# Node chain phase: the value projection and final-node output leave PSUM through the scalar engine, and the two score matmul streams are interleaved half step by half step

A Trainium2 kernel in raw Bass, reviewed for correctness before it was run.

## The reference

~~~python
import numpy as np
import jax
import jax.numpy as jnp
def _softmax(x, axis=-1):
    return jax.nn.softmax(x, axis=axis)
def _gelu(x):
    return jax.nn.gelu(x, approximate=True)
def _silu(x):
    return jax.nn.silu(x)
def _sigmoid(x):
    return jax.nn.sigmoid(x)
def _layernorm(x, axis=-1, eps=1e-05):
    m = jnp.mean(x, axis=axis, keepdims=True)
    v = jnp.var(x, axis=axis, keepdims=True)
    return (x - m) / jnp.sqrt(v + eps)
def _scatter_add(tgt, idx, src, axis=0):
    return tgt.at[idx].add(src)
def _segment_sum(src, seg, n):
    return jax.ops.segment_sum(src, seg, n)
kernel_name = 'mk_adaln_d1_jaxref_r8_1a29f8'
def setup_inputs(seed: int=0):
    np.random.seed(seed)
    _w = jnp.asarray
    def _L0_attn_setup():
        import jax, jax.numpy as jnp
        import numpy as np
        B, T, D, H, FFN = (2, 256, 128, 16, 512)
        K = D // H
        EPS = 1e-06
        LN_EPS = 1e-05
        LAM_MIN = 1e-08
        def _ln(x, w, b):
            m = x.mean(-1, keepdims=True)
            v = ((x - m) ** 2).mean(-1, keepdims=True)
            return (x - m) * jax.lax.rsqrt(v + LN_EPS) * w + b
        def _lion(phi_q, phi_k, v, lam):
            b, h, t, kk = phi_q.shape
            kv = v.shape[-1]
            to_t = lambda a: a.transpose(2, 0, 1, 3)
            qt, kt, vt, lt = (to_t(phi_q), to_t(phi_k), to_t(v), to_t(lam))
            S0 = jnp.zeros((b, h, kk, kv), phi_q.dtype)
            def fwd(S, inp):
                q_t, k_t, v_t, l_t = inp
                S = S * l_t[..., None] + k_t[..., None] * v_t[..., None, :]
                return (S, jnp.einsum('bhk,bhkv->bhv', q_t, S))
            _, out_f = jax.lax.scan(fwd, S0, (qt, kt, vt, lt))
            q_shift = jnp.concatenate([qt[:1], qt[:-1]], axis=0)
            def bwd(R, inp):
                qs_t, k_t, v_t, l_t = inp
                R = l_t[..., None] * (k_t[..., None] * v_t[..., None, :] + R)
                return (R, jnp.einsum('bhk,bhkv->bhv', qs_t, R))
            _, out_b = jax.lax.scan(bwd, S0, (q_shift, kt, vt, lt), reverse=True)
            out_b = jnp.concatenate([out_b[1:], jnp.zeros_like(out_b[:1])], axis=0)
            return (out_f + out_b).transpose(1, 2, 0, 3)
        key = jax.random.key(seed)
        ks = jax.random.split(key, 12)
        s = 0.02
        w = lambda k, shp: jax.random.normal(k, shp, jnp.float32) * s
        return {'x': jax.random.normal(ks[0], (B, T, D), jnp.float32), 'q_w': w(ks[1], (D, D)), 'q_b': jnp.zeros((D,), jnp.float32), 'k_w': w(ks[2], (D, D)), 'k_b': jnp.zeros((D,), jnp.float32), 'v_w': w(ks[3], (D, D)), 'v_b': jnp.zeros((D,), jnp.float32), 'o_w': w(ks[4], (D, D)), 'o_b': jnp.zeros((D,), jnp.float32), 'ln1_w': jnp.ones((D,), jnp.float32), 'ln1_b': jnp.zeros((D,), jnp.float32), 'ln2_w': jnp.ones((D,), jnp.float32), 'ln2_b': jnp.zeros((D,), jnp.float32), 'dec_w': w(ks[5], (D, H)), 'dec_b': jnp.full((H,), 5.0, jnp.float32), 'f1_w': w(ks[6], (D, FFN)), 'f1_b': jnp.zeros((FFN,), jnp.float32), 'f2_w': w(ks[7], (FFN, D)), 'f2_b': jnp.zeros((D,), jnp.float32)}
    _L0_attn_in = _L0_attn_setup()
    def _L0_ffn_setup():
        import jax, jax.numpy as jnp
        import numpy as np
        NUM_NOD = 6
        MAX_PREV = 5
        NUM_EDGE = 20
        D = 128
        H = 8
        LN_EPS = 1e-06
        def _layernorm(x, g, b):
            mu = jnp.mean(x, axis=-1, keepdims=True)
            var = jnp.mean(jnp.square(x - mu), axis=-1, keepdims=True)
            return (x - mu) * jax.lax.rsqrt(var + LN_EPS) * g + b
        def _mha(q, k, v, wq, wk, wv, wo):
            B, S, d = q.shape
            dh = d // H
            qh = (q @ wq).reshape(B, S, H, dh)
            kh = (k @ wk).reshape(B, S, H, dh)
            vh = (v @ wv).reshape(B, S, H, dh)
            scores = jnp.einsum('bqhd,bkhd->bhqk', qh, kh) / jnp.sqrt(jnp.asarray(dh, q.dtype))
            attn = jax.nn.softmax(scores, axis=-1)
            ctx = jnp.einsum('bhqk,bkhd->bqhd', attn, vh).reshape(B, S, d)
            return ctx @ wo
        key = jax.random.key(seed)
        ks = jax.random.split(key, 12)
        B, S = (8, 128)
        scale = 1.0 / np.sqrt(D)
        return {'inputs': jax.random.normal(ks[0], (B, S, D), jnp.float32), 'ew': jax.random.uniform(ks[1], (NUM_NOD, 3), jnp.float32), 'act_w': jax.random.uniform(ks[2], (NUM_NOD,), jnp.float32), 'We': jax.random.normal(ks[3], (NUM_EDGE, D, D), jnp.float32) * scale, 'be': jnp.zeros((NUM_EDGE, D), jnp.float32), 'Wq': jax.random.normal(ks[4], (NUM_NOD, D, D), jnp.float32) * scale, 'Wk': jax.random.normal(ks[5], (NUM_NOD, D, D), jnp.float32) * scale, 'Wv': jax.random.normal(ks[6], (NUM_NOD, D, D), jnp.float32) * scale, 'Wo': jax.random.normal(ks[7], (NUM_NOD, D, D), jnp.float32) * scale, 'ln_g': jnp.ones((D,), jnp.float32), 'ln_b': jnp.zeros((D,), jnp.float32)}
    _L0_ffn_in = _L0_ffn_setup()
    _L0_c = _w((lambda *s: np.random.randn(*s).astype(np.float32) * 0.05)(16, 128))
    _L0_wmod = _w((lambda *s: np.random.randn(*s).astype(np.float32) * 0.05)(128, 6 * 128) * 128 ** (-0.5))
    _d = {'L0_attn_x': _L0_attn_in['x'], 'L0_attn_q_w': _L0_attn_in['q_w'], 'L0_attn_q_b': _L0_attn_in['q_b'], 'L0_attn_k_w': _L0_attn_in['k_w'], 'L0_attn_k_b': _L0_attn_in['k_b'], 'L0_attn_v_w': _L0_attn_in['v_w'], 'L0_attn_v_b': _L0_attn_in['v_b'], 'L0_attn_o_w': _L0_attn_in['o_w'], 'L0_attn_o_b': _L0_attn_in['o_b'], 'L0_attn_ln1_w': _L0_attn_in['ln1_w'], 'L0_attn_ln1_b': _L0_attn_in['ln1_b'], 'L0_attn_ln2_w': _L0_attn_in['ln2_w'], 'L0_attn_ln2_b': _L0_attn_in['ln2_b'], 'L0_attn_dec_w': _L0_attn_in['dec_w'], 'L0_attn_dec_b': _L0_attn_in['dec_b'], 'L0_attn_f1_w': _L0_attn_in['f1_w'], 'L0_attn_f1_b': _L0_attn_in['f1_b'], 'L0_attn_f2_w': _L0_attn_in['f2_w'], 'L0_attn_f2_b': _L0_attn_in['f2_b'], 'L0_ffn_ew': _L0_ffn_in['ew'], 'L0_ffn_act_w': _L0_ffn_in['act_w'], 'L0_ffn_We': _L0_ffn_in['We'], 'L0_ffn_be': _L0_ffn_in['be'], 'L0_ffn_Wq': _L0_ffn_in['Wq'], 'L0_ffn_Wk': _L0_ffn_in['Wk'], 'L0_ffn_Wv': _L0_ffn_in['Wv'], 'L0_ffn_Wo': _L0_ffn_in['Wo'], 'L0_ffn_ln_g': _L0_ffn_in['ln_g'], 'L0_ffn_ln_b': _L0_ffn_in['ln_b'], 'L0_c': _L0_c, 'L0_wmod': _L0_wmod}
    _x0 = _d['L0_attn_x']
    _d['L0_attn_x'] = jax.random.normal(jax.random.fold_in(jax.random.key(seed), 1), (16, 512, 128), dtype=_x0.dtype)
    del _x0
    return _d
def reference(L0_attn_x, L0_attn_q_w, L0_attn_q_b, L0_attn_k_w, L0_attn_k_b, L0_attn_v_w, L0_attn_v_b, L0_attn_o_w, L0_attn_o_b, L0_attn_ln1_w, L0_attn_ln1_b, L0_attn_ln2_w, L0_attn_ln2_b, L0_attn_dec_w, L0_attn_dec_b, L0_attn_f1_w, L0_attn_f1_b, L0_attn_f2_w, L0_attn_f2_b, L0_ffn_ew, L0_ffn_act_w, L0_ffn_We, L0_ffn_be, L0_ffn_Wq, L0_ffn_Wk, L0_ffn_Wv, L0_ffn_Wo, L0_ffn_ln_g, L0_ffn_ln_b, L0_c, L0_wmod):
    def _L0_attn_ref(x, q_w, q_b, k_w, k_b, v_w, v_b, o_w, o_b, ln1_w, ln1_b, ln2_w, ln2_b, dec_w, dec_b, f1_w, f1_b, f2_w, f2_b):
        import jax, jax.numpy as jnp
        import numpy as np
        B, T, D, H, FFN = (2, 256, 128, 16, 512)
        K = D // H
        EPS = 1e-06
        LN_EPS = 1e-05
        LAM_MIN = 1e-08
        def _ln(x, w, b):
            m = x.mean(-1, keepdims=True)
            v = ((x - m) ** 2).mean(-1, keepdims=True)
            return (x - m) * jax.lax.rsqrt(v + LN_EPS) * w + b
        def _lion(phi_q, phi_k, v, lam):
            b, h, t, kk = phi_q.shape
            kv = v.shape[-1]
            to_t = lambda a: a.transpose(2, 0, 1, 3)
            qt, kt, vt, lt = (to_t(phi_q), to_t(phi_k), to_t(v), to_t(lam))
            S0 = jnp.zeros((b, h, kk, kv), phi_q.dtype)
            def fwd(S, inp):
                q_t, k_t, v_t, l_t = inp
                S = S * l_t[..., None] + k_t[..., None] * v_t[..., None, :]
                return (S, jnp.einsum('bhk,bhkv->bhv', q_t, S))
            _, out_f = jax.lax.scan(fwd, S0, (qt, kt, vt, lt))
            q_shift = jnp.concatenate([qt[:1], qt[:-1]], axis=0)
            def bwd(R, inp):
                qs_t, k_t, v_t, l_t = inp
                R = l_t[..., None] * (k_t[..., None] * v_t[..., None, :] + R)
                return (R, jnp.einsum('bhk,bhkv->bhv', qs_t, R))
            _, out_b = jax.lax.scan(bwd, S0, (q_shift, kt, vt, lt), reverse=True)
            out_b = jnp.concatenate([out_b[1:], jnp.zeros_like(out_b[:1])], axis=0)
            return (out_f + out_b).transpose(1, 2, 0, 3)
        bb, tt, dd = x.shape
        residual = x
        x_n = _ln(x, ln1_w, ln1_b)
        split = lambda y: y.reshape(bb, tt, H, K).transpose(0, 2, 1, 3)
        q = split(x_n @ q_w + q_b)
        k = split(x_n @ k_w + k_b)
        v = split(x_n @ v_w + v_b)
        phi_q = jax.nn.elu(q) + 1.0
        phi_k = jax.nn.elu(k) + 1.0
        lam = jax.nn.sigmoid(x_n @ dec_w + dec_b)
        lam = jnp.maximum(lam, LAM_MIN).transpose(0, 2, 1)
        lam = jnp.broadcast_to(lam[..., None], (bb, H, tt, K))
        v_ext = jnp.concatenate([v, jnp.ones((bb, H, tt, 1), v.dtype)], axis=-1)
        out = _lion(phi_q, phi_k, v_ext, lam)
        num, den = (out[..., :K], jnp.maximum(out[..., K:], EPS))
        attn = (num / den).transpose(0, 2, 1, 3).reshape(bb, tt, dd)
        x = residual + (attn @ o_w + o_b)
        x2 = _ln(x, ln2_w, ln2_b)
        h = jax.nn.gelu(x2 @ f1_w + f1_b, approximate=False)
        return x + (h @ f2_w + f2_b)
    def _L0_ffn_ref(inputs, ew, act_w, We, be, Wq, Wk, Wv, Wo, ln_g, ln_b):
        import jax, jax.numpy as jnp
        import numpy as np
        NUM_NOD = 6
        MAX_PREV = 5
        NUM_EDGE = 20
        D = 128
        H = 8
        LN_EPS = 1e-06
        def _layernorm(x, g, b):
            mu = jnp.mean(x, axis=-1, keepdims=True)
            var = jnp.mean(jnp.square(x - mu), axis=-1, keepdims=True)
            return (x - mu) * jax.lax.rsqrt(var + LN_EPS) * g + b
        def _mha(q, k, v, wq, wk, wv, wo):
            B, S, d = q.shape
            dh = d // H
            qh = (q @ wq).reshape(B, S, H, dh)
            kh = (k @ wk).reshape(B, S, H, dh)
            vh = (v @ wv).reshape(B, S, H, dh)
            scores = jnp.einsum('bqhd,bkhd->bhqk', qh, kh) / jnp.sqrt(jnp.asarray(dh, q.dtype))
            attn = jax.nn.softmax(scores, axis=-1)
            ctx = jnp.einsum('bhqk,bkhd->bqhd', attn, vh).reshape(B, S, d)
            return ctx @ wo
        nodes = {-1: inputs}
        lind = 0
        for c in range(NUM_NOD):
            nsrc = min(c + 1, MAX_PREV)
            snode = c - nsrc
            eq, ek, ev = (lind + nsrc - 1, lind, lind + nsrc // 2)
            in_q, in_k, in_v = (c - 1, snode, snode + nsrc // 2)
            q = ew[c, 0] * (nodes[in_q] @ We[eq] + be[eq])
            k = ew[c, 1] * (nodes[in_k] @ We[ek] + be[ek])
            v = ew[c, 2] * (nodes[in_v] @ We[ev] + be[ev])
            o = _mha(q, k, v, Wq[c], Wk[c], Wv[c], Wo[c])
            nodes[c] = act_w[c] * o + q
            lind += nsrc
        out = nodes[NUM_NOD - 1]
        return _layernorm(out, ln_g, ln_b)
    x = L0_attn_x
    mod = (_silu(L0_c) @ L0_wmod).reshape(L0_c.shape[0], 6, 1, -1)
    sa, ca, ga, sb, cb, gb = (mod[:, 0], mod[:, 1], mod[:, 2], mod[:, 3], mod[:, 4], mod[:, 5])
    ga = (2 * (ga >= 0) - 1) * jnp.maximum(jnp.abs(ga), 0.25)
    gb = (2 * (gb >= 0) - 1) * jnp.maximum(jnp.abs(gb), 0.25)
    h = _layernorm(x, axis=-1) * (1 + ca) + sa
    x = x + ga * _L0_attn_ref(h, L0_attn_q_w, L0_attn_q_b, L0_attn_k_w, L0_attn_k_b, L0_attn_v_w, L0_attn_v_b, L0_attn_o_w, L0_attn_o_b, L0_attn_ln1_w, L0_attn_ln1_b, L0_attn_ln2_w, L0_attn_ln2_b, L0_attn_dec_w, L0_attn_dec_b, L0_attn_f1_w, L0_attn_f1_b, L0_attn_f2_w, L0_attn_f2_b)
    h = _layernorm(x, axis=-1) * (1 + cb) + sb
    x = x + gb * _L0_ffn_ref(h, L0_ffn_ew, L0_ffn_act_w, L0_ffn_We, L0_ffn_be, L0_ffn_Wq, L0_ffn_Wk, L0_ffn_Wv, L0_ffn_Wo, L0_ffn_ln_g, L0_ffn_ln_b)
    return x
_drawn_inputs = setup_inputs
def setup_inputs(seed=0):
    import zlib
    import numpy as np
    out = dict(_drawn_inputs(seed))
    spreads = {'L0_attn_q_b': (0.0, 2.0),
     'L0_attn_k_b': (0.0, 2.0),
     'L0_attn_v_b': (0.0, 0.8),
     'L0_attn_o_b': (0.0, 0.318),
     'L0_attn_ln1_w': (1.0, 0.6),
     'L0_attn_ln1_b': (0.0, 0.8),
     'L0_attn_ln2_w': (1.0, 0.6),
     'L0_attn_ln2_b': (0.0, 0.8),
     'L0_attn_dec_b': (5.0, 0.6),
     'L0_attn_f1_b': (0.0, 0.8),
     'L0_attn_f2_b': (0.0, 0.337),
     'L0_ffn_be': (0.0, 0.1),
     'L0_ffn_ln_g': (1.0, 0.2),
     'L0_ffn_ln_b': (0.0, 0.361)}
    factors = {'L0_attn_q_w': 8.0,
     'L0_attn_k_w': 8.0,
     'L0_attn_v_w': 8.0,
     'L0_attn_o_w': 8.0,
     'L0_attn_dec_w': 8.0,
     'L0_attn_f1_w': 4.263,
     'L0_attn_f2_w': 3.831,
     'L0_ffn_Wq': 200.0,
     'L0_ffn_Wk': 200.0}
    for name, (base, spread) in spreads.items():
        noise = np.random.default_rng([zlib.crc32(name.encode()), seed]).standard_normal(out[name].shape)
        drawn = base * np.exp(spread * noise) if base else spread * noise
        out[name] = jnp.asarray(drawn.astype(out[name].dtype))
    for name, factor in factors.items():
        out[name] = (out[name] * factor).astype(out[name].dtype)
    return out
~~~

## The kernel before

This version passed the check below.

Parts that the change does not touch are left out, as marked.

~~~python
import numpy as np
import concourse.bass as bass
from concourse import mybir
from contextlib import ExitStack
FP32 = mybir.dt.float32
BF16 = mybir.dt.bfloat16
ALU = mybir.AluOpType
ACT = mybir.ActivationFunctionType
AX = mybir.AxisListType
P = 128
B, T, D = 16, 512, 128
CH = T // P
LH, LK = 16, 8
FFN = 512
FC = FFN // P
LION_EPS, LAM_MIN = 1e-6, 1e-8
LW = 2 * LK
LR = LH // 4
HEADS_FROM, HEAD_TIME = 35, 3.2
DONE = HEADS_FROM + HEAD_TIME * LH
TIMES = DONE + 31
NODES, MAX_PREV = 6, 5
MH, DH = 8, 16
MG = MH // 4
PARTS = 6
SROWS = PARTS * DH
K_PART = (0, 0, 1, 1, 0, 2)
Q_PART = (0, 1, 0, 1, 2, 0)
# ... lines 29 to 35 left out
WIRING = node_inputs()
class Steps:
    def __init__(self, sem, names):
# ... lines 39 to 41 left out
        self.next = [0] * len(sem)
    def sig(self, lane, name):
        assert self.names[self.next[lane]] == name, (self.names[self.next[lane]], name)
        self.next[lane] = (self.next[lane] + 1) % len(self.names)
# ... lines 46 to 53 left out
def modulation_phase(nc, a, mod_rows):
    ctx = ExitStack()
    with ctx:
        def sb(name, shape, dt=FP32):
            return ctx.enter_context(nc.sbuf_tensor("m_" + name, shape, dt))
        def sem(name):
            return ctx.enter_context(nc.semaphore("m_" + name))
# ... lines 61 to 64 left out
        ps = ctx.enter_context(nc.psum_tensor("m_ps", [P, 2, 512], FP32))
# ... lines 66 to 69 left out
        def _(sync):
            sync.dma_start(cT[:], a["c"].rearrange("b d -> d b"), allow_slow_non_contiguous=True).then_inc(loaded, 16)
            sync.dma_start(wmod[:], a["wmod"]).then_inc(loaded, 16)
            sync.wait_ge(dve_done, 11)
            sync.dma_start(mod_rows, mod[:].rearrange("b k n -> b (k n)")).then_inc(stored, 16)
            sync.wait_ge(stored, 16)
        @block.scalar
        def _(ac):
            ac.wait_ge(loaded, 32)
            ac.activation(ex[:], cT[:], ACT.Exp, scale=-1.0).then_inc(exp_done, 1)
        @block.tensor
        def _(pe):
# ... lines 82 to 86 left out
        def _(ve):
            ve.wait_ge(exp_done, 1)
            ve.tensor_scalar(one_ex[:], ex[:], 1.0, None, ALU.add).then_inc(dve_done, 1)
            ve.wait_ge(dve_done, 1)
# ... lines 91 to 105 left out
def decay_attention_phase(nc, a, mod_rows, x_mid):
    ctx = ExitStack()
    with ctx:
        def sb(name, shape, dt=FP32):
            return ctx.enter_context(nc.sbuf_tensor("a_" + name, shape, dt))
        def sems(name):
            return [ctx.enter_context(nc.semaphore(f"a_{name}{p}")) for p in range(2)]
# ... lines 113 to 159 left out
        ps = ctx.enter_context(nc.psum_tensor("a_ps", [P, 8, T], FP32))
# ... lines 161 to 164 left out
        ld_const = ctx.enter_context(nc.semaphore("a_const_loaded"))
        picks_ready = ctx.enter_context(nc.semaphore("a_picks_ready"))
        pads_zero = ctx.enter_context(nc.semaphore("a_pads_zero"))
        x_loaded, x_stored = sems("x_loaded"), sems("x_stored")
        heads, rounds = range(LH), range(LR)
        def norm(tag):
            return [tag + s for s in ("stats", "aggr", "eps", "out")]
        def divided(r):
            return [f"floor{r}", f"inv{r}", f"attn{r}"]
        V = Steps(sems("vector_steps"), norm("ln1") + norm("ln2") + ["tq", "tk", "zb", "vaug", "ll", "ll3", "llrep",
# ... lines 175 to 177 left out
        S = Steps(sems("scalar_steps"), ["xnT", "rq", "rk", "eq", "ek", "ez", "lnz", "e1t", "e2t", "etok"]
                  + sum([([f"un{(i - 5) // 4}"] if i >= 5 and i % 4 == 1 else []) + [f"abs{i}", f"dec{i}"] for i in heads], [])
                  + [f"un{LR - 1}", "attnT", "xn2T"] + [f"gelu{m}" for m in range(FC)])
        G = Steps(sems("gpsimd_steps"), ["ln1rstd", "h1", "h", "ln2rstd", "hob", "phiq", "phik", "qf", "qb"]
                  + [f"sp{i}" for i in range(6)]
                  + ["ln3rstd", "x1f", "gy", "xo"])
        M = Steps(sems("tensor_steps"), ["tr1", "qT", "kT", "dec", "v", "ct", "ce1", "ce2", "tok", "ktok",
# ... lines 185 to 188 left out
        N_CONST = 16 * (14 + 6 + 3 + 1)
# ... lines 190 to 288 left out
        def _(ve):
# ... lines 290 to 321 left out
            def s_vaug(it, p):
                ve.wait_ge(M.sem[p], M.at("v", it))
                ve.tensor_tensor(vaug[p][:, :, 0:LH, 0:LK], bank(p, 0).rearrange("p (c h v) -> p c h v", c=CH, h=LH),
                                 rows[:, 0:1, :].rearrange("p a (h v) -> p a h v", h=LH).broadcast_to([P, CH, LH, LK]), ALU.add).then_inc(V.sig(p, "vaug"), 1)
            def s_ll(it, p):
                ve.wait_ge(S.sem[p], S.at("lnz", it))
# ... lines 328 to 348 left out
            def s_states(it, p):
# ... lines 350 to 353 left out
                ve.wait_ge(M.sem[p], M.at("F01", it))
                ve.tensor_copy(flat(st[p][:, 0]), bank(p, 0)[:, 0:half]).then_inc(V.sig(p, "s1"), 1)
                ve.wait_ge(M.sem[p], M.at("F2G3", it))
                ve.tensor_copy(flat(st[p][:, 5]), bank(p, 1)[:, half:2 * half]).then_inc(V.sig(p, "r2"), 1)
                ve.wait_ge(V.sem[p], V.at("s1", it))
                ve.scalar_tensor_tensor(flat(st[p][:, 1]), flat(st[p][:, 0]), e[1], bank(p, 0)[:, half:2 * half], ALU.mult, ALU.add).then_inc(V.sig(p, "s2"), 1)
                ve.wait_ge(V.sem[p], V.at("s2", it))
                ve.scalar_tensor_tensor(flat(st[p][:, 2]), flat(st[p][:, 1]), e[2], bank(p, 1)[:, 0:half], ALU.mult, ALU.add).then_inc(V.sig(p, "s3"), 1)
                ve.wait_ge(M.sem[p], M.at("G12", it))
                ve.scalar_tensor_tensor(flat(st[p][:, 4]), flat(st[p][:, 5]), e[2], bank(p, 2)[:, half:2 * half], ALU.mult, ALU.add).then_inc(V.sig(p, "r1"), 1)
                ve.wait_ge(V.sem[p], V.at("r1", it))
                ve.scalar_tensor_tensor(flat(st[p][:, 3]), flat(st[p][:, 4]), e[1], bank(p, 2)[:, 0:half], ALU.mult, ALU.add).then_inc(V.sig(p, "r0"), 1)
            def s_mask(i):
                def go(it, p):
# ... lines 368 to 411 left out
        def _(ac):
# ... lines 413 to 444 left out
            def s_un(r):
                def go(it, p):
                    ac.wait_ge(M.sem[p], M.at(f"intra{4 * r + 3}", it))
                    if r:
                        ac.wait_ge(M.sem[p], M.at(f"turn{r - 1}", it))
                    ac.activation(un[p][:], bank(p, 1 + r % 2), ACT.Copy).then_inc(S.sig(p, f"un{r}"), 1)
                return go
            def s_attnT(it, p):
                ac.wait_ge(M.sem[p], M.at("back", it))
                ac.activation(attnT[p][:], bank(p, 3), ACT.Copy).then_inc(S.sig(p, "attnT"), 1)
            def s_xn2T(it, p):
                ac.wait_ge(M.sem[p], M.at("tr2", it))
# ... lines 457 to 467 left out
        def _(pe):
# ... lines 469 to 505 left out
            def s_sums(it, p):
# ... lines 507 to 512 left out
                one(bank(p, 0)[:, 0:half], kf[p], 0)
                one(bank(p, 0)[:, half:2 * half], kf[p], 1).then_inc(M.sig(p, "F01"), 1)
                one(bank(p, 1)[:, 0:half], kf[p], 2)
                one(bank(p, 1)[:, half:2 * half], kb[p], 3).then_inc(M.sig(p, "F2G3"), 1)
                one(bank(p, 2)[:, 0:half], kb[p], 1)
                one(bank(p, 2)[:, half:2 * half], kb[p], 2).then_inc(M.sig(p, "G12"), 1)
            def diff(it, p, i):
                pe.wait_ge(S.sem[p], S.at(f"abs{i - 1}" if i else "etok", it))
# ... lines 521 to 597 left out
class Count:
    AHEAD = 4
# ... lines 600 to 605 left out
def chain_weights(nc, a, w):
    ctx = ExitStack()
    with ctx:
        def sb(name, shape, dt=FP32):
            return ctx.enter_context(nc.sbuf_tensor("w_" + name, shape, dt))
# ... lines 611 to 620 left out
        ps = ctx.enter_context(nc.psum_tensor("w_ps", [P, 8, 512], FP32))
        loaded = ctx.enter_context(nc.semaphore("w_loaded"))
        sem = [[ctx.enter_context(nc.semaphore("w_" + n))] for n in ("tensor_steps", "vector_steps")]
        M = Steps(sem[0], ["turned", "joined", "biases", "bo"])
        V = Steps(sem[1], ["ordered", "turned", "joined", "biases", "wo", "bo"])
# ... lines 626 to 647 left out
        ALL = 16 * (8 + 3 * NODES)
# ... lines 649 to 673 left out
        def _(ve):
            ve.wait_ge(loaded, ALL)
            for c in range(NODES):
                for dst, src in ((w["wq"], edge_q), (wkd, wkv[:, 0])):
                    ins = ve.tensor_copy(dst[:, c, :].rearrange("p (d h) -> p d h", h=MH), src[:, c, :].rearrange("p (h d) -> p d h", h=MH))
            ins.then_inc(V.sig(0, "ordered"), 1)
            ve.wait_ge(M.sem[0], M.at("turned", 0))
# ... lines 681 to 699 left out
LANES = 4
SLOTS = NODES * LANES
TILE = {-1: 0, 0: 1, 1: 2, 2: 3, 3: 4, 4: 0, 5: 2}
RING = 4
PRING = 3
SCALE = DH ** -0.5
def node_chain_phase(nc, a, w, mod_rows, x_mid, out):
    ctx = ExitStack()
    with ctx:
        def sb(name, shape, dt=FP32):
            return ctx.enter_context(nc.sbuf_tensor("b_" + name, shape, dt))
        counts = []
        def count(name, events, slots=SLOTS, by=1):
            counts.append(Count(ctx.enter_context(nc.semaphore("b_" + name)), events, slots, by))
# ... lines 714 to 723 left out
        stats, mv, var, rstd = sb("stats", [P, CH, 6]), sb("mv", [P, CH, 2]), sb("var", [P, CH, 1]), sb("rstd", [P, CH, 1])
        hx = [sb(f"hx{n}", [P, CH, D]) for n in range(2)]
        qf, kf, rest = sb("qf", [P, T]), sb("kf", [P, T]), sb("rest", [P, T])
        qp, kp = ([sb(f"{n}{i}", [P, 3, T], BF16) for i in range(2)] for n in ("qp", "kp"))
        qst, kst = ([sb(f"{n}{i}", [SROWS + 2, MH, T], BF16) for i in range(RING)] for n in ("qst", "kst"))
        vaug = [sb(f"vaug{i}", [P, CH, MH, 2 * DH]) for i in range(RING)]
        mx = [sb(f"mx{i}", [P, MH, CH]) for i in range(2)]
        nm = [sb(f"nm{g}", [P, CH, 2, 4], BF16) for g in range(MG)]
        nrow = [sb(f"nrow{g}", [8, T], BF16) for g in range(MG)]
# ... lines 733 to 736 left out
        ps = ctx.enter_context(nc.psum_tensor("b_ps", [P, 8, T], FP32))
        s1_bank = [ps[:, n, :] for n in range(2)]
        s2_bank = [ps[:, 2 + 2 * n:4 + 2 * n, :] for n in range(2)]
        ctx_bank, misc = ps[:, 6, :], ps[:, 7, :]
        loaded = ctx.enter_context(nc.semaphore("b_const_loaded"))
        ones_ready = ctx.enter_context(nc.semaphore("b_ones_ready"))
        filled = ctx.enter_context(nc.semaphore("b_filled"))
        x_in, x_again, stored = ([count(f"{n}{i}", 1, LANES // 2, by) for i in range(2)]
                                 for n, by in (("x_in", 32), ("x_again", 32), ("stored", 16)))
        h_stats, h_aggr, h_eps, h_out = (count(n, 1, LANES) for n in ("h_stats", "h_aggr", "h_eps", "h_out"))
        h_rstd, h_scaled, h_ready, h_turned, n0_ready = (count(n, 1, LANES) for n in
                                                         ("h_rstd", "h_scaled", "h_ready", "h_turned", "n0_ready"))
        o_turned, o_stats, o_aggr, o_eps, o_norm = (count(n, 1, LANES) for n in ("o_turned", "o_stats", "o_aggr", "o_eps", "o_norm"))
        o_rstd, o_gain, o_scaled, o_ready = (count(n, e, LANES) for n, e in (("o_rstd", 1), ("o_gain", 1), ("o_scaled", 2), ("o_ready", 1)))
        k_raw, q_raw, qq_raw, v_raw = (count(n, 1) for n in ("k_raw", "q_raw", "qq_raw", "v_raw"))
        k_ready, q_ready, qq_ready, v_ready = (count(n, 1) for n in ("k_ready", "q_ready", "qq_ready", "v_ready"))
        k_split, q_split = count("k_split", 4), count("q_split", 4)
        k_stacked, q_stacked = ([count(f"{n}{i}", PARTS, SLOTS // 2, 16) for i in range(2)] for n in ("k_stacked", "q_stacked"))
        s1_done, max_done = count("s1_done", MH * CH), count("max_done", MH * CH)
        max_split, max_turned, max_row = count("max_split", 2 * MG), count("max_turned", MG), count("max_row", MG)
        max_stacked = [count(f"max_stacked{g}", 1, by=16) for g in range(MG)]
        UNITS = MG * CH
        s2_done, exp_done, pv_done = count("s2_done", 2 * UNITS), count("exp_done", 2 * UNITS), count("pv_done", UNITS)
        ctx_out, ctx_turned, den_inv, ctx_norm = (count(n, MG) for n in ("ctx_out", "ctx_turned", "den_inv", "ctx_norm"))
        ctx_back, ctxT_ready, o_raw, node_ready = (count(n, 1) for n in ("ctx_back", "ctxT_ready", "o_raw", "node_ready"))
        N_CONST = 16 * 3
        block = ctx.enter_context(nc.Block())
        def lane(s):
            return s % LANES
        def node_of(s):
            return s // LANES % NODES
        def tile(s, n):
            return node[lane(s)][TILE[n]]
        def last_node(s):
            return node_of(s) == NODES - 1
        def wait_node(eng, it, s, n):
            group = s // SLOTS
            if n < 0:
                eng.wait_ge(n0_ready.sem, n0_ready.at(it, group * LANES + lane(s)))
            else:
                eng.wait_ge(node_ready.sem, node_ready.at(it, group * SLOTS + n * LANES + lane(s)))
        INPUT = SLOTS - LANES - 2
        def run(eng, inputs, time):
# ... lines 780 to 789 left out
        def _(sync):
# ... lines 791 to 795 left out
            def stack(it, s, parts, order, split, dst, done):
                sync.wait_ge(split.sem, split.at(it, s, 3))
                for i, part in enumerate(order):
                    src = parts[s % 2][:, part, :]
                    sync.dma_start(dst[s % RING][i * DH:(i + 1) * DH], src).then_inc(done[s % 2].sem, 16)
            def store_max(it, s, g):
                sync.wait_ge(max_row.sem, max_row.at(it, s, g))
                for_h = qst[s % RING][SROWS:SROWS + 2, 4 * g:4 * g + 4, :]
                sync.dma_start(for_h, nrow[g][:]).then_inc(max_stacked[g].sem, 16)
            def load(it, n):
                b = sync.snap(it * LANES + n) if n >= LANES or not isinstance(it, int) else n
# ... lines 807 to 814 left out
            def store(it, n):
                b = it * LANES + n if isinstance(it, int) else sync.snap(it * LANES + n)
                sync.wait_ge(o_ready.sem, o_ready.at(it, n))
                sync.dma_start(out[bass.ds(b, 1)].rearrange("a (c p) n -> (a p) c n", p=P), hx[n % 2][:]).then_inc(stored[n % 2].sem, 16)
            def time(it, t, valid):
                if INPUT <= t < INPUT + LANES and valid(SLOTS):
# ... lines 821 to 823 left out
                if valid(t + 2):
                    stack(it, t + 2, kp, K_PART, k_split, kst, k_stacked)
                    stack(it, t + 2, qp, Q_PART, q_split, qst, q_stacked)
                if valid(t + 1):
# ... lines 828 to 832 left out
            for n in range(2):
                sync.wait_ge(stored[n].sem, stored[n].at(B // LANES, -1))
        @block.gpsimd
        def _(gp):
# ... lines 837 to 851 left out
            def split(it, s, ready, whole, parts, stacked, done, before):
                gp.wait_ge(ready.sem, ready.at(it, s))
                gp.wait_ge(stacked[s % 2].sem, stacked[s % 2].at(it, (s - 2) // 2, PARTS - 1))
                p = parts[s % 2]
                z = zero[:].broadcast_to([P, T])
# ... lines 857 to 862 left out
                gp.wait_ge(done.sem, done.at(it, s, 2))
                gp.wait_ge(s2_done.sem, s2_done.at(it, s - RING, 2 * UNITS - 1))
                gp.tensor_tensor(p[:, 2, :], rest[:], p[:, 1, :], ALU.subtract).then_inc(done.sem, 1)
            def output(it, s):
                n = lane(s)
                gp.wait_ge(o_eps.sem, o_eps.at(it, n))
                gp.tensor_tensor(rstd[:], var[:], minus_half[:], ALU.pow).then_inc(o_rstd.sem, 1)
                gp.wait_ge(x_again[n % 2].sem, x_again[n % 2].at(it, n // 2))
                gp.wait_ge(o_scaled.sem, o_scaled.at(it, n - 1, 1))
# ... lines 872 to 874 left out
                gp.tensor_tensor(xo[n % 2][:], xo[n % 2][:], gated[:, 1:2, :].broadcast_to(rows), ALU.add).then_inc(o_scaled.sem, 1)
                gp.wait_ge(o_norm.sem, o_norm.at(it, n))
                gp.tensor_tensor(hx[n % 2][:], hx[n % 2][:], gated[:, 0:1, :].broadcast_to(rows), ALU.mult).then_inc(o_scaled.sem, 1)
                gp.wait_ge(o_scaled.sem, o_scaled.at(it, n, 1))
                gp.tensor_tensor(hx[n % 2][:], hx[n % 2][:], xo[n % 2][:], ALU.add).then_inc(o_ready.sem, 1)
            def time(it, t, valid):
                if valid(t + 3):
                    split(it, t + 3, k_ready, kf, kp, k_stacked, k_split, (q_split, t + 2))
                if INPUT <= t < INPUT + LANES and valid(SLOTS):
                    input_norm(it, LANES + t - INPUT)
                if t >= 1 and last_node(t - 1):
                    output(it, t - 1)
                if valid(t + 3):
                    split(it, t + 3, qq_ready, qf, qp, q_stacked, q_split, (k_split, t + 3))
            run(gp, input_norm, time)
        @block.vector
        def _(ve):
            for i in range(RING):
                ins = ve.memset(kst[i][SROWS:SROWS + 2], 1.0)
            ins.then_inc(ones_ready, 1)
            ve.wait_ge(loaded, N_CONST)
            ve.wait_ge(filled, 1)
            def norm(it, n, src, dst, eps, stats_c, aggr_c, eps_c, rstd_c, out_c):
                for c in range(CH):
                    ins = ve.bn_stats(stats[:, c, :], src[:, c, :])
# ... lines 900 to 911 left out
            def input_norm(it, n):
                ve.wait_ge(x_in[n % 2].sem, x_in[n % 2].at(it, n // 2))
                norm(it, n, xi[n % 2], xi[n % 2], 1e-5, h_stats, h_aggr, h_eps, h_rstd, h_out)
            def maxima(it, s, half_step):
                for k in (2 * half_step, 2 * half_step + 1):
                    ve.wait_ge(s1_done.sem, s1_done.at(it, s, k))
                    ve.tensor_reduce(mx[s % 2][:, k // CH, k % CH:k % CH + 1], s1_bank[k % 2], AX.X, ALU.max).then_inc(max_done.sem, 1)
            def split_max(it, s, g):
                ve.wait_ge(max_done.sem, max_done.at(it, s, (4 * g + 4) * CH - 1))
                ve.wait_ge(max_turned.sem, max_turned.at(it, s - 1, g))
                m = mx[s % 2][:, 4 * g:4 * g + 4, :].rearrange("p h c -> p c h")
# ... lines 923 to 925 left out
            def normalise(it, s, g):
                ve.wait_ge(ctx_turned.sem, ctx_turned.at(it, s, g))
                turned = misc.rearrange("p (c h w) -> p (c h) w", c=CH, h=4)
                ve.reciprocal(rden[:].rearrange("p c h w -> p (c h) w"), turned[:, :, DH:DH + 1]).then_inc(den_inv.sem, 1)
                ve.wait_ge(den_inv.sem, den_inv.at(it, s, g))
                if g == 0:
                    ve.wait_ge(ctx_back.sem, ctx_back.at(it, s - 1))
                ve.tensor_tensor(ctxn[:, :, 64 * g:64 * g + 64].rearrange("p c (h d) -> p c h d", h=4),
                                 misc.rearrange("p (c h w) -> p c h w", c=CH, h=4)[:, :, :, 0:DH],
                                 rden[:].broadcast_to([P, CH, 4, DH]), ALU.mult).then_inc(ctx_norm.sem, 1)
            def finish_node(it, s):
                ve.wait_ge(o_raw.sem, o_raw.at(it, s))
                c = node_of(s)
                x = tile(s, c)
                ve.scalar_tensor_tensor(x[:], misc, w["bo"][:, c:c + 1], x[:], ALU.add, ALU.add).then_inc(node_ready.sem, 1)
            def values(it, s):
                ve.wait_ge(v_raw.sem, v_raw.at(it, s))
                ve.wait_ge(pv_done.sem, pv_done.at(it, s - RING, UNITS - 1))
                ve.tensor_copy(vaug[s % RING][:, :, :, 0:DH], misc.rearrange("p (c h d) -> p c h d", c=CH, h=MH)).then_inc(v_ready.sem, 1)
            def output(it, s):
                n = lane(s)
                ve.wait_ge(o_turned.sem, o_turned.at(it, n))
                ve.wait_ge(stored[n % 2].sem, stored[n % 2].at(it, n // 2 - 1))
                norm(it, n, misc.rearrange("p (c n) -> p c n", c=CH), hx[n % 2], 1e-6, o_stats, o_aggr, o_eps, o_rstd, o_norm)
            def time(it, t, valid):
                for hs in range(2 * UNITS):
                    if valid(t + 1):
                        maxima(it, t + 1, hs)
                        if hs == 7:
                            split_max(it, t + 1, 0)
                        if hs == 15:
                            split_max(it, t + 1, 1)
                    if hs == 3 and INPUT <= t < INPUT + LANES and valid(SLOTS):
                        input_norm(it, LANES + t - INPUT)
                    if hs == 4 and t >= 1:
                        normalise(it, t - 1, 1)
                    if hs == 8 and t >= 1:
                        finish_node(it, t - 1)
                    if hs == 11 and t >= 1 and last_node(t - 1):
                        output(it, t - 1)
                    if hs == 13 and valid(t):
                        normalise(it, t, 0)
                    if hs == 14 and valid(t + 3):
                        values(it, t + 3)
            run(ve, input_norm, time)
        @block.scalar
        def _(ac):
            ac.wait_ge(loaded, N_CONST)
            def first_node(it, n):
                ac.wait_ge(h_turned.sem, h_turned.at(it, n))
                ac.activation(node[lane(n)][TILE[-1]][:], misc, ACT.Copy).then_inc(n0_ready.sem, 1)
            def exps(it, s, hs):
                n = UNITS * s + hs // 2
                ac.wait_ge(s2_done.sem, s2_done.at(it, s, hs))
                if hs % 2 == 0:
                    m = n - PRING
                    ac.wait_ge(pv_done.sem, pv_done.at(it, m // UNITS, m % UNITS))
                ac.activation(prob[n % PRING][:, 2 * (hs % 2):2 * (hs % 2) + 2, :], s2_bank[hs % 2], ACT.Exp).then_inc(exp_done.sem, 1)
            def keys(it, s):
                c = node_of(s)
                ac.wait_ge(k_raw.sem, k_raw.at(it, s))
                ac.wait_ge(k_split.sem, k_split.at(it, s - 1, 3))
                ac.activation(kf[:], misc, ACT.Identity, bias=w["bk"][:, c:c + 1]).then_inc(k_ready.sem, 1)
            def node_queries(it, s):
                c = node_of(s)
                ac.wait_ge(q_raw.sem, q_raw.at(it, s))
                ac.activation(tile(s, c)[:], misc, ACT.Identity, bias=w["bq"][:, c:c + 1], scale=w["eq"][:, c:c + 1]).then_inc(q_ready.sem, 1)
            def head_queries(it, s):
                ac.wait_ge(qq_raw.sem, qq_raw.at(it, s))
                ac.wait_ge(q_split.sem, q_split.at(it, s - 1, 3))
                ac.activation(qf[:], misc, ACT.Copy, scale=SCALE).then_inc(qq_ready.sem, 1)
            def max_rows(it, s, g):
                ac.wait_ge(max_turned.sem, max_turned.at(it, s, g))
                ac.wait_ge(max_stacked[g].sem, max_stacked[g].at(it, s - 1))
                ac.activation(nrow[g][:], misc.bitcast(BF16)[0:8, 0:T], ACT.Copy).then_inc(max_row.sem, 1)
            def context(it, s, g):
                ac.wait_ge(pv_done.sem, pv_done.at(it, s, CH * g + CH - 1))
                ac.wait_ge(ctx_turned.sem, ctx_turned.at(it, s - 1, g))
                ac.activation(ctxu[g][:], ctx_bank, ACT.Copy).then_inc(ctx_out.sem, 1)
            def context_back(it, s):
                ac.wait_ge(ctx_back.sem, ctx_back.at(it, s))
                ac.wait_ge(o_raw.sem, o_raw.at(it, s - 1))
                ac.activation(ctxT[:], misc, ACT.Copy).then_inc(ctxT_ready.sem, 1)
            def time(it, t, valid):
                for hs in range(2 * UNITS):
# ... lines 1011 to 1016 left out
                    if hs == 2 and valid(t):
                        max_rows(it, t, 1)
                    if hs == 5 and INPUT + 1 <= t < INPUT + 1 + LANES and valid(SLOTS):
                        first_node(it, LANES + t - INPUT - 1)
                    if hs == 6 and t >= 1:
                        context_back(it, t - 1)
                    if hs == 9 and valid(t):
                        context(it, t, 0)
                    if hs == 9 and valid(t + 1):
                        max_rows(it, t + 1, 0)
                    if hs == 10 and valid(t + 3):
                        node_queries(it, t + 3)
                    if hs == 12 and valid(t + 3):
                        head_queries(it, t + 3)
            run(ac, first_node, time)
        @block.tensor
        def _(pe):
            pe.wait_ge(loaded, N_CONST)
            pe.wait_ge(filled, 2)
            pe.wait_ge(ones_ready, 1)
            free = [None]
            def shared(it, reader, s, k=0):
                if free[0]:
                    c, s0, k0 = free[0]
                    pe.wait_ge(c.sem, c.at(it, s0, k0))
                free[0] = (reader, s, k)
            def transposes(src):
                for c in range(CH):
                    ins = pe.transpose(misc[:, c * P:(c + 1) * P], src[:, c * P:(c + 1) * P], ident[:])
                return ins
            def first_node(it, n):
                shared(it, n0_ready, n)
                pe.wait_ge(h_ready.sem, h_ready.at(it, n))
                transposes(xi[n % 2][:].rearrange("p c n -> p (c n)")).then_inc(h_turned.sem, 1)
            def scores_by_query(it, s, hs):
                h = hs // 2
                for k in (2 * hs, 2 * hs + 1):
                    if k == 0:
                        pe.wait_ge(k_stacked[s % 2].sem, k_stacked[s % 2].at(it, s // 2, PARTS - 1))
                        pe.wait_ge(q_stacked[s % 2].sem, q_stacked[s % 2].at(it, s // 2, PARTS - 1))
                    m = s * MH * CH + k - 2
                    pe.wait_ge(max_done.sem, max_done.at(it, m // (MH * CH), m % (MH * CH)))
                    c = k % CH
                    pe.matmul(s1_bank[k % 2], qst[s % RING][0:SROWS, h, c * P:(c + 1) * P], kst[s % RING][0:SROWS, h, :],
                              start=True, stop=True).then_inc(s1_done.sem, 1)
            def scores_by_key(it, s, hs):
                u = hs // 2
                g, c = u // CH, u % CH
                if hs % (2 * CH) == 0:
                    pe.wait_ge(max_stacked[g].sem, max_stacked[g].at(it, s))
                m = s * 2 * UNITS + hs - 2
                pe.wait_ge(exp_done.sem, exp_done.at(it, m // (2 * UNITS), m % (2 * UNITS)))
                for j in range(2):
                    h = 4 * g + 2 * (hs % 2) + j
                    ins = pe.matmul(s2_bank[hs % 2][:, j, :], kst[s % RING][:, h, c * P:(c + 1) * P], qst[s % RING][:, h, :],
                                    start=True, stop=True)
                ins.then_inc(s2_done.sem, 1)
            def weigh_values(it, s, u):
                g, c = u // CH, u % CH
                pe.wait_ge(exp_done.sem, exp_done.at(it, s, 2 * u + 1))
                if c == 0:
                    if g:
                        pe.wait_ge(ctx_out.sem, ctx_out.at(it, s, 0))
                    else:
                        pe.wait_ge(ctx_out.sem, ctx_out.at(it, s - 1, 1))
                        pe.wait_ge(v_ready.sem, v_ready.at(it, s))
                for j in range(4):
                    ins = pe.matmul(ctx_bank[32 * j:32 * j + 32, :], vaug[s % RING][:, c, 4 * g + j, :], prob[(UNITS * s + u) % PRING][:, j, :],
                                    start=(c == 0), stop=(c == CH - 1))
                ins.then_inc(pv_done.sem, 1)
            def turn_max(it, s, g):
                shared(it, max_row, s, g)
                pe.wait_ge(max_split.sem, max_split.at(it, s, 2 * g + 1))
                for c in range(CH):
                    ins = pe.transpose(misc.bitcast(BF16)[0:8, c * P:(c + 1) * P], nm[g][:, c].rearrange("p a h -> p (a h)"), identb[:])
                ins.then_inc(max_turned.sem, 1)
            def turn_context(it, s, g):
                shared(it, ctx_norm, s, g)
                pe.wait_ge(ctx_out.sem, ctx_out.at(it, s, g))
                transposes(ctxu[g]).then_inc(ctx_turned.sem, 1)
            def turn_back(it, s):
                shared(it, ctxT_ready, s)
                pe.wait_ge(ctx_norm.sem, ctx_norm.at(it, s, 1))
                transposes(ctxn[:].rearrange("p c n -> p (c n)")).then_inc(ctx_back.sem, 1)
            def project_out(it, s):
                shared(it, node_ready, s)
                pe.wait_ge(ctxT_ready.sem, ctxT_ready.at(it, s))
                pe.matmul(misc, w["wo"][:, node_of(s), :], ctxT[:], start=True, stop=True).then_inc(o_raw.sem, 1)
            def keys(it, s):
                c = node_of(s)
                n = WIRING[c][1][1]
                shared(it, k_ready, s)
                wait_node(pe, it, s, n)
                pe.matmul(misc, w["wk"][:, c, :], tile(s, n)[:], start=True, stop=True).then_inc(k_raw.sem, 1)
            def node_queries(it, s):
                c = node_of(s)
                n = WIRING[c][1][0]
                shared(it, q_ready, s)
                wait_node(pe, it, s, n)
                pe.matmul(misc, w["wqe"][:, c, :], tile(s, n)[:], start=True, stop=True).then_inc(q_raw.sem, 1)
            def head_queries(it, s):
                c = node_of(s)
                shared(it, qq_ready, s)
                pe.wait_ge(q_ready.sem, q_ready.at(it, s))
                pe.matmul(misc, w["wq"][:, c, :], tile(s, c)[:], start=True, stop=True).then_inc(qq_raw.sem, 1)
            def values(it, s):
                c = node_of(s)
                n = WIRING[c][1][2]
                shared(it, v_ready, s)
                wait_node(pe, it, s, n)
                for k in range(CH):
                    ins = pe.matmul(misc[:, k * D:(k + 1) * D], tile(s, n)[:, k * P:(k + 1) * P], w["wv"][:, c, :], start=True, stop=True)
                ins.then_inc(v_raw.sem, 1)
            def output(it, s):
                shared(it, o_norm, lane(s))
                pe.wait_ge(node_ready.sem, node_ready.at(it, s))
                transposes(tile(s, NODES - 1)).then_inc(o_turned.sem, 1)
            def time(it, t, valid):
                if t == 1:
                    free[0] = (v_ready, LANES - 1, 0)
                for hs in range(2 * UNITS):
                    if valid(t):
                        scores_by_key(it, t, hs)
                    if valid(t + 1):
                        scores_by_query(it, t + 1, hs)
                    if hs % 2 == 1:
                        if hs > 1 and valid(t):
                            weigh_values(it, t, hs // 2 - 1)
                        if hs == 1 and t >= 1:
                            weigh_values(it, t - 1, UNITS - 1)
                    if hs == 1 and valid(t + 3):
                        keys(it, t + 3)
                    if hs == 2 and valid(t):
                        turn_max(it, t, 1)
                    if hs == 4 and t >= 1:
                        turn_context(it, t - 1, 1)
                    if hs == 5 and INPUT + 1 <= t < INPUT + 1 + LANES and valid(SLOTS):
# ... lines 1154 to 1160 left out
                    if hs == 10 and valid(t + 3):
                        node_queries(it, t + 3)
                    if hs == 11 and t >= 1 and last_node(t - 1):
                        output(it, t - 1)
                    if hs == 12 and valid(t + 3):
                        head_queries(it, t + 3)
                    if hs == 13 and valid(t):
                        turn_context(it, t, 0)
                    if hs == 14 and valid(t + 3):
                        values(it, t + 3)
            run(pe, first_node, time)
def build(nc, a, out):
    mod_rows = nc.dram_tensor("mod_rows", (B, 6 * D), FP32, kind="Internal").ap()
    x_mid = nc.dram_tensor("x_mid", (B, T, D), FP32, kind="Internal").ap()
# ... lines 1175 to 1177 left out
    with ctx:
        w = {n: ctx.enter_context(nc.sbuf_tensor("chain_" + n, [P, NODES, D], FP32)) for n in ("wqe", "wq", "wk", "wv", "wo")}
        w |= {n: ctx.enter_context(nc.sbuf_tensor("chain_" + n, [P, NODES], FP32)) for n in ("bq", "bk", "bo", "eq")}
        chain_weights(nc, a, w)
        node_chain_phase(nc, a, w, mod_rows, x_mid, out)
_ATTN = ["x", "q_w", "q_b", "k_w", "k_b", "v_w", "v_b", "o_w", "o_b", "ln1_w", "ln1_b", "ln2_w", "ln2_b",
         "dec_w", "dec_b", "f1_w", "f1_b", "f2_w", "f2_b"]
_CHAIN = ["ew", "act_w", "We", "be", "Wq", "Wk", "Wv", "Wo", "ln_g", "ln_b"]
def constants():
# ... lines 1187 to 1192 left out
    c["c_denrow_a"] = same & (p[:, None] % 32 == LK)
    c["c_denrow_b"] = same & (p[:, None] % 32 == DH)
    c["c_floor"] = np.where(p % 32 // LK == 1, LION_EPS, np.finfo(np.float32).min)[:, None]
    c = {k: np.ascontiguousarray(v, dtype=np.float32) for k, v in c.items()}
    return c
def kernel(**inputs):
# ... lines 1199 to 1206 left out
    for name, value in given.items():
        arrays[f"in_{name}"] = v = np.ascontiguousarray(value)
        aps[name] = nc.dram_tensor(f"in_{name}", v.shape, mybir.dt.from_np(v.dtype), kind="ExternalInput").ap()
    out = nc.dram_tensor("out", (B, T, D), FP32, kind="ExternalOutput").ap()
# ... lines 1211 to 1214 left out
~~~

## The change

The change relieves the vector engine in the node chain phase. The copy of the value projection into `vaug`, and the copy of the transposed last node out of `misc`, become scalar-engine activations; the layer norm then runs in place in `hx`, and a new count `o_copied` frees `misc` as soon as the copy is done. On the tensor engine, each step alternates single matmuls of `scores_by_query` and `scores_by_key`, with the leading stream swapped on odd steps.

~~~diff
--- before.py
+++ after.py
@@ -745,9 +745,9 @@
                                  for n, by in (("x_in", 32), ("x_again", 32), ("stored", 16)))
         h_stats, h_aggr, h_eps, h_out = (count(n, 1, LANES) for n in ("h_stats", "h_aggr", "h_eps", "h_out"))
         h_rstd, h_scaled, h_ready, h_turned, n0_ready = (count(n, 1, LANES) for n in
                                                          ("h_rstd", "h_scaled", "h_ready", "h_turned", "n0_ready"))
-        o_turned, o_stats, o_aggr, o_eps, o_norm = (count(n, 1, LANES) for n in ("o_turned", "o_stats", "o_aggr", "o_eps", "o_norm"))
+        o_turned, o_copied, o_stats, o_aggr, o_eps, o_norm = (count(n, 1, LANES) for n in ("o_turned", "o_copied", "o_stats", "o_aggr", "o_eps", "o_norm"))
         o_rstd, o_gain, o_scaled, o_ready = (count(n, e, LANES) for n, e in (("o_rstd", 1), ("o_gain", 1), ("o_scaled", 2), ("o_ready", 1)))
         k_raw, q_raw, qq_raw, v_raw = (count(n, 1) for n in ("k_raw", "q_raw", "qq_raw", "v_raw"))
         k_ready, q_ready, qq_ready, v_ready = (count(n, 1) for n in ("k_ready", "q_ready", "qq_ready", "v_ready"))
         k_split, q_split = count("k_split", 4), count("q_split", 4)
@@ -937,17 +937,12 @@
                 ve.wait_ge(o_raw.sem, o_raw.at(it, s))
                 c = node_of(s)
                 x = tile(s, c)
                 ve.scalar_tensor_tensor(x[:], misc, w["bo"][:, c:c + 1], x[:], ALU.add, ALU.add).then_inc(node_ready.sem, 1)
-            def values(it, s):
-                ve.wait_ge(v_raw.sem, v_raw.at(it, s))
-                ve.wait_ge(pv_done.sem, pv_done.at(it, s - RING, UNITS - 1))
-                ve.tensor_copy(vaug[s % RING][:, :, :, 0:DH], misc.rearrange("p (c h d) -> p c h d", c=CH, h=MH)).then_inc(v_ready.sem, 1)
             def output(it, s):
                 n = lane(s)
-                ve.wait_ge(o_turned.sem, o_turned.at(it, n))
-                ve.wait_ge(stored[n % 2].sem, stored[n % 2].at(it, n // 2 - 1))
-                norm(it, n, misc.rearrange("p (c n) -> p c n", c=CH), hx[n % 2], 1e-6, o_stats, o_aggr, o_eps, o_rstd, o_norm)
+                ve.wait_ge(o_copied.sem, o_copied.at(it, n))
+                norm(it, n, hx[n % 2], hx[n % 2], 1e-6, o_stats, o_aggr, o_eps, o_rstd, o_norm)
             def time(it, t, valid):
                 for hs in range(2 * UNITS):
                     if valid(t + 1):
                         maxima(it, t + 1, hs)
@@ -964,10 +959,8 @@
                     if hs == 11 and t >= 1 and last_node(t - 1):
                         output(it, t - 1)
                     if hs == 13 and valid(t):
                         normalise(it, t, 0)
-                    if hs == 14 and valid(t + 3):
-                        values(it, t + 3)
             run(ve, input_norm, time)
         @block.scalar
         def _(ac):
             ac.wait_ge(loaded, N_CONST)
@@ -993,8 +986,17 @@
             def head_queries(it, s):
                 ac.wait_ge(qq_raw.sem, qq_raw.at(it, s))
                 ac.wait_ge(q_split.sem, q_split.at(it, s - 1, 3))
                 ac.activation(qf[:], misc, ACT.Copy, scale=SCALE).then_inc(qq_ready.sem, 1)
+            def values(it, s):
+                ac.wait_ge(v_raw.sem, v_raw.at(it, s))
+                ac.wait_ge(pv_done.sem, pv_done.at(it, s - RING, UNITS - 1))
+                ac.activation(vaug[s % RING][:, :, :, 0:DH], misc.rearrange("p (c h d) -> p c h d", c=CH, h=MH), ACT.Copy).then_inc(v_ready.sem, 1)
+            def output(it, s):
+                n = lane(s)
+                ac.wait_ge(o_turned.sem, o_turned.at(it, n))
+                ac.wait_ge(stored[n % 2].sem, stored[n % 2].at(it, n // 2 - 1))
+                ac.activation(hx[n % 2][:].rearrange("p c n -> p (c n)"), misc, ACT.Copy).then_inc(o_copied.sem, 1)
             def max_rows(it, s, g):
                 ac.wait_ge(max_turned.sem, max_turned.at(it, s, g))
                 ac.wait_ge(max_stacked[g].sem, max_stacked[g].at(it, s - 1))
                 ac.activation(nrow[g][:], misc.bitcast(BF16)[0:8, 0:T], ACT.Copy).then_inc(max_row.sem, 1)
@@ -1025,10 +1027,14 @@
                     if hs == 9 and valid(t + 1):
                         max_rows(it, t + 1, 0)
                     if hs == 10 and valid(t + 3):
                         node_queries(it, t + 3)
+                    if hs == 11 and t >= 1 and last_node(t - 1):
+                        output(it, t - 1)
                     if hs == 12 and valid(t + 3):
                         head_queries(it, t + 3)
+                    if hs == 14 and valid(t + 3):
+                        values(it, t + 3)
             run(ac, first_node, time)
         @block.tensor
         def _(pe):
             pe.wait_ge(loaded, N_CONST)
@@ -1047,31 +1053,31 @@
             def first_node(it, n):
                 shared(it, n0_ready, n)
                 pe.wait_ge(h_ready.sem, h_ready.at(it, n))
                 transposes(xi[n % 2][:].rearrange("p c n -> p (c n)")).then_inc(h_turned.sem, 1)
-            def scores_by_query(it, s, hs):
-                h = hs // 2
-                for k in (2 * hs, 2 * hs + 1):
-                    if k == 0:
-                        pe.wait_ge(k_stacked[s % 2].sem, k_stacked[s % 2].at(it, s // 2, PARTS - 1))
-                        pe.wait_ge(q_stacked[s % 2].sem, q_stacked[s % 2].at(it, s // 2, PARTS - 1))
-                    m = s * MH * CH + k - 2
-                    pe.wait_ge(max_done.sem, max_done.at(it, m // (MH * CH), m % (MH * CH)))
-                    c = k % CH
-                    pe.matmul(s1_bank[k % 2], qst[s % RING][0:SROWS, h, c * P:(c + 1) * P], kst[s % RING][0:SROWS, h, :],
-                              start=True, stop=True).then_inc(s1_done.sem, 1)
-            def scores_by_key(it, s, hs):
+            def scores_by_query(it, s, hs, half):
+                h, k = hs // 2, 2 * hs + half
+                if k == 0:
+                    pe.wait_ge(k_stacked[s % 2].sem, k_stacked[s % 2].at(it, s // 2, PARTS - 1))
+                    pe.wait_ge(q_stacked[s % 2].sem, q_stacked[s % 2].at(it, s // 2, PARTS - 1))
+                m = s * MH * CH + k - 2
+                pe.wait_ge(max_done.sem, max_done.at(it, m // (MH * CH), m % (MH * CH)))
+                c = k % CH
+                pe.matmul(s1_bank[k % 2], qst[s % RING][0:SROWS, h, c * P:(c + 1) * P], kst[s % RING][0:SROWS, h, :],
+                          start=True, stop=True).then_inc(s1_done.sem, 1)
+            def scores_by_key(it, s, hs, half):
                 u = hs // 2
                 g, c = u // CH, u % CH
-                if hs % (2 * CH) == 0:
-                    pe.wait_ge(max_stacked[g].sem, max_stacked[g].at(it, s))
-                m = s * 2 * UNITS + hs - 2
-                pe.wait_ge(exp_done.sem, exp_done.at(it, m // (2 * UNITS), m % (2 * UNITS)))
-                for j in range(2):
-                    h = 4 * g + 2 * (hs % 2) + j
-                    ins = pe.matmul(s2_bank[hs % 2][:, j, :], kst[s % RING][:, h, c * P:(c + 1) * P], qst[s % RING][:, h, :],
-                                    start=True, stop=True)
-                ins.then_inc(s2_done.sem, 1)
+                if half == 0:
+                    if hs % (2 * CH) == 0:
+                        pe.wait_ge(max_stacked[g].sem, max_stacked[g].at(it, s))
+                    m = s * 2 * UNITS + hs - 2
+                    pe.wait_ge(exp_done.sem, exp_done.at(it, m // (2 * UNITS), m % (2 * UNITS)))
+                h = 4 * g + 2 * (hs % 2) + half
+                ins = pe.matmul(s2_bank[hs % 2][:, half, :], kst[s % RING][:, h, c * P:(c + 1) * P], qst[s % RING][:, h, :],
+                                start=True, stop=True)
+                if half == 1:
+                    ins.then_inc(s2_done.sem, 1)
             def weigh_values(it, s, u):
                 g, c = u // CH, u % CH
                 pe.wait_ge(exp_done.sem, exp_done.at(it, s, 2 * u + 1))
                 if c == 0:
@@ -1127,19 +1133,22 @@
                 for k in range(CH):
                     ins = pe.matmul(misc[:, k * D:(k + 1) * D], tile(s, n)[:, k * P:(k + 1) * P], w["wv"][:, c, :], start=True, stop=True)
                 ins.then_inc(v_raw.sem, 1)
             def output(it, s):
-                shared(it, o_norm, lane(s))
+                shared(it, o_copied, lane(s))
                 pe.wait_ge(node_ready.sem, node_ready.at(it, s))
                 transposes(tile(s, NODES - 1)).then_inc(o_turned.sem, 1)
             def time(it, t, valid):
                 if t == 1:
                     free[0] = (v_ready, LANES - 1, 0)
                 for hs in range(2 * UNITS):
-                    if valid(t):
-                        scores_by_key(it, t, hs)
-                    if valid(t + 1):
-                        scores_by_query(it, t + 1, hs)
+                    for half in range(2):
+                        if valid(t + 1) and hs % 2 == 0:
+                            scores_by_query(it, t + 1, hs, half)
+                        if valid(t):
+                            scores_by_key(it, t, hs, half)
+                        if valid(t + 1) and hs % 2 == 1:
+                            scores_by_query(it, t + 1, hs, half)
                     if hs % 2 == 1:
                         if hs > 1 and valid(t):
                             weigh_values(it, t, hs // 2 - 1)
                         if hs == 1 and t >= 1:
~~~

## The check

The check is the build for the chip, then a run in the instruction-level simulator with its race detector on. The run must end, and the outputs must be finite and agree with the reference within bounds. The ways it can end:

A. it passes
B. a data race: two accesses to the same memory (SBUF, PSUM or DRAM) that nothing orders, a PSUM bank conflict among them
C. a semaphore race: a wait that different increments can meet, or an increment or clear that is not ordered with a wait and can change what the wait sees
D. deadlock or hang: instructions wait on each other for ever, whether the build finds the cycle, the simulator stops, or the run times out
E. NaN or inf turns up in an output or on the way
F. wrong values: finite, but they differ from the reference by more than the check allows
G. a read of memory that was never written or still holds another tile's data, or an access out of bounds
H. the build refuses the kernel: no space, an operand or instruction that the hardware rules do not allow, or a check of the builder such as low-precision accumulation
I. the chip stops the program with an error

## The review, before the run

**`misc` (bank 7).** In `output`, PE writes `misc` behind `shared(it, o_copied, lane(s))`, and ACT reads it after `o_turned`. The next PE user (`head_queries`, or `turn_context(t, 0)` when no later slot exists) waits for `o_copied`. VE no longer reads `misc` there, so releasing on the copy is enough. In `values`, ACT reads after `v_raw` and increments `v_ready`. The next user waits for it, including across the loop edge through `free[0] = (v_ready, LANES - 1, 0)`.

**`hx`.** ACT writes after `stored[n % 2].at(it, n // 2 - 1)`. That DMA followed `o_ready`, hence the earlier gpsimd and vector accesses. VE waits for `o_copied` and normalises in place, as `input_norm` already does with `xi`. Gpsimd still waits for `o_norm`. Dropping VE's own `stored` wait is covered transitively.

**`vaug`.** The reader four slots back is covered by `pv_done.at(it, s - RING, UNITS - 1)`. VE and PE wait for `filled`; ACT does not. ACT's write follows `v_raw`, and PE passed `pe.wait_ge(filled, 2)` before its first matmul, so the initial fill is ordered. The unwritten half of each head keeps its fill.

**Counts.** `o_copied` has one event over `LANES` slots. ACT increments it once for each of t = 21 to 24, under the same condition as the VE and PE calls. `v_ready` keeps one increment per slot, now from ACT alone. One extra semaphore is taken from the 256 on the core, of which some are reserved.

**Score banks.** For step hs, half 0 and half 1 write the two separate banks of `s2_bank[hs % 2]`. The `exp_done` wait at half 0 guards both, because PE runs in order. `s2_done` rises only on half 1, so `exps` sees both banks written. The skill's tensor-engine page says matmuls complete in program order. Query matmuls use k = 2·hs + half, head k // 4 = hs // 2, and wait for `max_done` k − 2, as before. Every score matmul is a complete group in its own bank, so interleaving cannot disturb accumulation. At hs 15 the last `s2_done` still follows every read of that slot's `qst` and `kst`, since its queries ran one time earlier.

**Deadlock.** This deserves the most work. `s2_done(hs)` used to need VE maxima of step hs − 2; it now needs those of step hs − 1, and therefore the VE tail of hs − 2.
- VE hs 4 `normalise(t-1, 1)` needs PE hs 4 and the ACT max row of hs 2. The query matmuls of PE hs 5 need only the maxima of VE hs 4, which precede that tail.
- VE hs 8 `finish_node` needs ACT hs 6, which needs PE hs 6 and VE hs 5.
- VE hs 11 `output` needs ACT hs 11. That needs `s2_done(11)`, where k = 22 waits for maximum 20 of VE hs 10. It also needs PE's `output` at hs 11, which waits for `exp_done` 9, ACT hs 10 and VE hs 8. No cycle.
- VE hs 13 needs ACT hs 12. PE hs 12 waits for maxima 22 and 23, issued before VE's `output`.
- ACT hs 14 needs PE hs 14, which needs VE hs 13. Nothing returns to ACT hs 14.
- At hs 0 the query now leads and waits for stacks issued one time earlier. These do not depend on the current slot's key scores.
- ACT's `stored` wait for n = 2 at t = 23 needs the store of n = 0, whose gpsimd and vector work belongs to time 21. The visible sync waits on ACT are max rows at hs 2 and hs 9 or older splits.

**Shapes and rules.** `misc` as [128, 4, 8, 16] matches the strided `vaug` slice with three free dimensions, fp32 to fp32. `hx` flattens to 512 columns, one bank. ACT may read PSUM.

**Numerics.** The copies are fp32, the matmuls are the same, and the norm reads the same values.

**Least trusted.** The tightened PE–VE–ACT coupling around hs 11, and the indirect ordering of `vaug` against its fill. Part of the sync program and of `norm` is not visible.

Chances: A 90%, B 3%, C 1%, D 3%, E 0.5%, F 1%, G 0.5%, H 0.7%, I 0.3%.

Forecast: A

## The result

The version passed the check.

## Which parts matter

Each of these was run through the same check:

- the change without its part at lines 941 to 949 (from `def values(it, s):`) of the kernel before: failed with a data race ("PsumBankConflict: PSUM bank conflict (core 0): DVE READ(b_ps) and the earlier Activation READ(b_ps) both use PSUM bank 7, partitions 0-31, and nothing orders them: the earlier instruction is Activation instruction #1396 and engine DVE is only synchronized with Activation instructions through #1394. Two engines may not access one 2048-byte PSUM bank within the same 32-partition quadrant at the same time, reads included and whether or not their bytes overlap (here partitions 0-127 on Activation and 0-127 on DVE): the bank is one single-ported RAM per parti")

## Why

The risky resource is `misc`, PSUM bank 7, which PE, ACT and VE use in turn. For the last node, PE transposes into it after `shared(it, o_copied, lane(s))`. ACT waits for `o_turned`, copies the whole bank into `hx[n % 2]` and increments `o_copied`. VE now waits for `ve.wait_ge(o_copied.sem, o_copied.at(it, n))` and runs `norm` with `hx[n % 2]` as both source and destination. So the bank has one reader here, and the next PE user waits for the end of that read.

The run with the part at lines 941 to 949 left out decides this point. VE's `output` then still waits for `o_turned` and passes `misc` to `norm`, while ACT waits for the same `o_turned` and copies `misc`. The call of VE's `values` is not in that part and stays deleted, so the double read comes from `output`. The tool reports "DVE READ(b_ps) and the earlier Activation READ(b_ps) both use PSUM bank 7, partitions 0-31, and nothing orders them". Two reads suffice: the Trainium skill, "PSUM — Partial Sum Buffer", says two engines may not use the same bank and quadrant at once, reads included. That variant also frees `misc` on `o_copied` while VE may still be reading, so a PE overwrite was possible too; the run stopped at the read conflict.

**`hx`.** ACT overwrites it, so the wait for the previous store moved with the write: `ac.wait_ge(stored[n % 2].sem, stored[n % 2].at(it, n // 2 - 1))`. The store itself waits for `o_ready`, which gpsimd raises after using VE's result, so VE's and gpsimd's older accesses are covered as well. Without that line ACT could write into a buffer that a DMA is still reading (not run).

**`vaug`.** ACT's copy keeps both old waits: `v_raw`, and `pv_done.at(it, s - RING, UNITS - 1)` for the reader four slots back. ACT has no wait for `filled`, but `v_raw` comes from PE, which passed `pe.wait_ge(filled, 2)` first. VE's definition and call of `values` are both gone, so `v_ready` still rises once per slot. A call left on both engines would raise it twice per slot (not run).

**Score banks.** The two matmuls of a key step write the two banks of `s2_bank[hs % 2]`. The `exp_done` wait at half 0 covers both, since PE issues half 1 later. `if half == 1:` guards the increment of `s2_done`, so `exps` starts only after both banks are written. An increment at half 0 would let ACT read the second bank early (not run). Each score matmul has `start=True, stop=True` and a bank of its own, so a query matmul between two key matmuls disturbs no accumulation.

**Waiting cycles.** The last key matmul of step hs now stands behind a query matmul that needs a maximum of VE step hs − 1, where it used to need step hs − 2. At hs 11 the query with k = 22 needs maximum 20, issued in VE step 10, before VE's `output` at hs 11 waits for ACT. At hs 12 the queries need maxima 22 and 23. VE issues those at the start of step 11, also before that wait. So in the printed code neither ACT's copy nor PE's step 12 waits for the VE `output` of the same time. The passing run shows that no hang occurs for these sizes.

No run separates the interleaving from the moved copies, so whether the interleaving is needed is not settled. The evidence also says nothing about speed, which the move was meant to improve.

## On a chip

The pass leaves the speed open: whether moving the copies to the scalar engine and interleaving the matmuls gains time is shown by nothing here. The Trainium skill, "ScalarE: Activation LUTs", says that copy is in every table set, so the moved copies should need no table switch beside `ACT.Exp`; no chip run is shown.

## The review in hindsight

The forecast was right. The step that decided it was "VE no longer reads `misc` there, so releasing on the copy is enough". The passing run bears it out, and the run without the change at lines 941 to 949 shows why it matters: once VE reads `misc` beside ACT's copy, the check fails with a conflict on bank 7. The review spoke there of releasing the bank to PE; it did not add that the same edit keeps two readers apart, which is the fault that the run reported first.

The deadlock work was also sound. It saw that `s2_done(hs)` now needs the maxima of step hs − 1. It then used real numbers: k = 22 waits for maximum 20 of VE step 10, and step 12 waits for maxima 22 and 23, which VE issues before its own wait in `output`. It found the indirect order of `vaug` against its fill, through `pe.wait_ge(filled, 2)` and `v_raw`; the printed waits support that chain, though the fill itself is in a part left out. Of its two least trusted places, the coupling around hs 11 did not hang in the passing run, and no race on `vaug` was reported. No real flaw stands in the way of its conclusion.

## What to carry to other kernels

When the evacuation of a PSUM bank moves to another engine, the old engine must stop reading the bank in the same change, or have its read ordered against the new reader's: two unordered reads of one bank and quadrant by two engines are already a conflict. Check that the old reader takes the copy after a new semaphore, and that the bank is released by the last engine that still reads it. Move the wait that protects the copy's destination along with the write.
